# A change to a kernel

A Trainium2 kernel in raw Bass. Each change is traced through the code before it is run; then its result is given, and at the end why.

## The inputs

The reference program's inputs, by name, type and shape:

~~~text
L0_attn_x: float32 [2, 2048, 2048]
L0_attn_A_log: float32 [2048, 16]
L0_attn_D: float32 [2048]
L0_attn_x_proj_w: float32 [96, 2048]
L0_attn_dt_proj_w: float32 [2048, 64]
L0_attn_dt_proj_b: float32 [2048]
L0_ffn_W_res: float32 [16, 2048]
L0_ffn_W_pre: float32 [4, 2048]
L0_ffn_W_post: float32 [4, 2048]
L0_ffn_H_res_base: float32 [4, 4]
L0_ffn_H_pre_base: float32 [4]
L0_ffn_H_post_base: float32 [4]
L0_ffn_gate: float32 [1]
L0_ffn_W_branch: float32 [512, 512]
~~~

## The kernel

This version passes the check below. Parts that the changes do not touch are left out, as marked.

~~~python
from contextlib import ExitStack
import concourse.bass as bass
from concourse import mybir
F32 = mybir.dt.float32
ALU = mybir.AluOpType
ACT = mybir.ActivationFunctionType
AX = mybir.AxisListType
P = 128
BATCH, SEQ, D = 2, 2048, 2048
TOKENS = BATCH * SEQ
STREAMS = 4
W = D // STREAMS
KB = W // P
DT = D // P
TPR = P // STREAMS
Q = 4
GT = Q * TPR
G = 8
R = G * Q
BLOCKS = TOKENS // (G * GT)
GH = 2 * G
HALVES = TOKENS // (GH * GT)
RING = 4
S = 16
RANK = 64
NP = RANK + 2 * S
NL = 24
T = 512
CHUNKS = TOKENS // T
CPB = SEQ // T
LN_EPS = 1e-5
RMS_EPS = 1.1920929e-07
TAU_INV = 10.0
ITERS_PER_ABSORB = 7
ABSORBS = 7
ASKS = 6 + 2 * ABSORBS
STEPS = 22 + (6 * ITERS_PER_ABSORB - 1) * ABSORBS
EXP_AND_LN = "natural_log_exp_and_others"
ONE, TWO = 1, 2
C_IDENT = 0
C_HALF = C_IDENT + P
C_SEL = C_HALF + 8
C_STREAM = C_SEL + Q * P
C_TOKEN = C_STREAM + STREAMS
C_COLS = C_TOKEN + TPR
class Memory:
    def __init__(self, nc, ctx, tag):
        self.nc, self.ctx, self.tag = nc, ctx, tag
    def sb(self, name, shape):
        return self.ctx.enter_context(self.nc.sbuf_tensor(f"{self.tag}_{name}", shape, F32))
    def ps(self, name, shape):
        return self.ctx.enter_context(self.nc.psum_tensor(f"{self.tag}_{name}", shape, F32))
def signals(nc, ctx, tag, names, pairs=("stored",)):
    s = {n: ctx.enter_context(nc.semaphore(f"{tag}_{n}")) for n in names}
    for n in pairs:
        s[n] = [ctx.enter_context(nc.semaphore(f"{tag}_{n}{h}")) for h in range(2)]
    return s
class Chain:
    def __init__(self, eng, sem, base):
        self.eng, self.sem, self.base, self.steps = eng, sem, base, 0
    def done(self, ins):
        ins.then_inc(self.sem, 1)
        self.steps += 1
    def wait(self):
        self.eng.wait_ge(self.sem, self.base + self.steps)
    def then(self, ins):
        self.done(ins)
        self.wait()
def bcast(ap, shape):
    return ap.broadcast_to(shape)
def row_statistics(nc, e, m, s, rows, b, rms):
    V = nc.vector
    with e.Fori(0, G // 2, 1) as gg:
        for h in range(2):
            e.wait_ge(s["loaded"][h], 16 + (b * (G // 2) + gg + 1) * 16)
            for q in range(Q):
                r = (gg * 2 + h) * Q + q
                V.bn_stats(m.bn[:, bass.ds(r, 1), :], rows[:, bass.ds((b % 2) * R + r, 1), :]).then_inc(s["bn"], 1)
    e.wait_ge(s["bn"], b * R + R)
    c = Chain(e, s["stat"], b * (28 if rms else 20))
    c.done(V.tensor_tensor(m.mvc[:, 0, :], m.bn[:, :, 1], m.bn[:, :, 4], ALU.add))
    c.done(V.tensor_tensor(m.dev[:, :], m.bn[:, :, 1], m.bn[:, :, 4], ALU.subtract))
    c.then(V.tensor_tensor(m.dev2[:, :], m.bn[:, :, 2], m.bn[:, :, 5], ALU.add))
    c.then(V.tensor_tensor(m.dev[:, :], m.dev[:, :], m.dev[:, :], ALU.mult))
    c.then(V.scalar_tensor_tensor(m.mvc[:, 1, :], m.dev[:, :], W / 4, m.dev2[:, :], ALU.mult, ALU.add))
    c.done(V.transpose(m.mT[:, 0, :], m.mvc[:, 0, :]))
    c.then(V.transpose(m.mT[:, 1, :], m.mvc[:, 1, :]))
    mT = m.mT[:, 0, :].rearrange("p (t j) -> p t j", j=STREAMS)
    vT = m.mT[:, 1, :].rearrange("p (t j) -> p t j", j=STREAMS)
    dT = m.dT[:, :].rearrange("p (t j) -> p t j", j=STREAMS)
    mean, rstd, shift, ms, std = (m.tok[:, k, :] for k in range(5))
    c.then(V.tensor_reduce(m.sum8[:, :], mT, AX.X, ALU.add))
    c.done(V.tensor_scalar(mean, m.sum8[:, :], 1.0 / (2 * STREAMS), None, ALU.mult))
    c.then(V.tensor_scalar(m.t8[:, :], m.sum8[:, :], 1.0 / STREAMS, None, ALU.mult))
    c.then(V.tensor_tensor(dT, mT, bcast(m.t8[:, :].unsqueeze(2), [P, 8, STREAMS]), ALU.subtract))
    c.then(V.tensor_tensor(dT, dT, dT, ALU.mult))
    c.then(V.scalar_tensor_tensor(dT, dT, W / 4, vT, ALU.mult, ALU.add))
    c.then(V.tensor_reduce(m.var8[:, :], dT, AX.X, ALU.add))
    V.tensor_scalar(m.ve[:, :], m.var8[:, :], 1.0 / D, LN_EPS, ALU.mult, ALU.add).then_inc(s["ve"], 1)
    e.wait_ge(s["pow"], (b * 2 if rms else b) + 1)
    if rms:
        c.then(V.tensor_scalar(m.var8[:, :], m.var8[:, :], 1.0 / D, None, ALU.mult))
        c.then(V.tensor_tensor(m.t8[:, :], m.var8[:, :], m.pow1[:, :], ALU.mult))
        c.then(V.tensor_tensor(m.t8[:, :], m.t8[:, :], m.pow1[:, :], ALU.mult))
        V.tensor_scalar(m.msq[:, :], m.t8[:, :], RMS_EPS, None, ALU.add).then_inc(s["ve"], 1)
        e.wait_ge(s["pow"], b * 2 + 2)
        c.done(V.tensor_tensor(rstd, m.pow1[:, :], m.pow2[:, :], ALU.mult))
        c.then(V.tensor_tensor(ms, m.msq[:, :], m.pow2[:, :], ALU.mult))
        c.then(V.tensor_tensor(m.t8[:, :], m.ve[:, :], m.pow1[:, :], ALU.mult))
        c.then(V.tensor_tensor(std, m.t8[:, :], ms, ALU.mult))
    else:
        c.then(V.tensor_copy(rstd, m.pow1[:, :]))
    c.then(V.scalar_tensor_tensor(shift, mean, -1.0, rstd, ALU.mult, ALU.mult))
    n = 5 if rms else 3
    c.then(V.tensor_copy(m.tokx[:, 0:8 * n, :], bcast(
        m.tok[:, 0:n, :].rearrange("p a t -> p (a t)").unsqueeze(2), [P, 8 * n, STREAMS])))
    for k in range(n):
        ins = V.transpose(m.rowt[:, k, :], m.tokx[:, 8 * k:8 * k + 8, :].rearrange("p t j -> p (t j)"))
        c.then(ins) if k == n - 1 else c.done(ins)
    V.tensor_copy(m.row[:, 0:n, bass.ds(b * R, R)], m.rowt[:, 0:n, :]).then_inc(s["row"], 1)
    assert c.steps == (28 if rms else 20), c.steps
def normalise(nc, m, tile, r):
    return nc.scalar.activation(tile, tile, ACT.Identity, scale=m.row[:, 1, bass.ds(r, 1)],
                                bias=m.row[:, 2, bass.ds(r, 1)])
def load_groups(sp, s, rows, src):
    for h in range(2):
        sp.sem_inc(s["loaded"][h], 16)
    def load(n, h):
        sp.wait_ge(s["loaded"][h], (n // 2 + 1) * 16)
        sp.dma_start(rows[:, bass.ds((n % (2 * G)) * Q, Q), :],
                     rows_of(src, n)).then_inc(s["loaded"][h], 16)
# ... lines 132 to 134 left out
    with sp.Fori(G, BLOCKS * G // 2, 1) as i:
        for h in range(2):
            sp.wait_ge(s["tp_full"], (i * 2 + h - 2 * G + 1) * KB)
            load(i * 2 + h, h)
def rows_of(x, n):
    return x[bass.ts(n, Q * P), :].rearrange("(q p) c -> p q c", p=P)
# ... lines 141 to 153 left out
def pool_roots(nc, e, m, s, b, rms):
    e.wait_ge(s["ve"], (b * 2 if rms else b) + 1)
    nc.gpsimd.tensor_tensor(m.pow1[:, :], m.ve[:, :], m.minus_half, ALU.pow).then_inc(s["pow"], 1)
    if rms:
        e.wait_ge(s["ve"], b * 2 + 2)
        nc.gpsimd.tensor_tensor(m.pow2[:, :], m.msq[:, :], m.minus_half, ALU.pow).then_inc(s["pow"], 1)
def ffn_program(nc, tag, s, src, dst, consts, w_logit, base, gate, w_branch):
    with ExitStack() as ctx:
        m = Memory(nc, ctx, tag)
        V, A, PE, POOL = nc.vector, nc.scalar, nc.tensor, nc.gpsimd
        const = m.sb("const", [P, C_COLS])
# ... lines 165 to 172 left out
        xT = ring[:, 0:2 * Q, :].rearrange("p (h a) (b t) -> p h (a b) t", h=2, t=GT)
# ... lines 174 to 179 left out
        z, pr, tmp = (m.sb(n, [P, GH, 16]) for n in ("z", "pr", "tmp"))
        uv, luv = (m.sb(n, [P, 2, GH, 4]) for n in ("uv", "luv"))
        sm = m.sb("sm", [P, GH, 4])
# ... lines 183 to 203 left out
        def _(sp):
            sp.dma_start(const[:, :], consts).then_inc(s["const"], 16)
            sp.dma_start(wl[:, :, :], w_logit).then_inc(s["weights"], 16)
            sp.dma_start(wb[:, :, :], w_branch).then_inc(s["weights"], 16)
            sp.dma_start(base_b[:, :], base.partition_broadcast(P)).then_inc(s["weights"], 16)
            sp.dma_start(gate_b[:, :], gate.partition_broadcast(P)).then_inc(s["weights"], 16)
            load_groups(sp, s, xh, src)
            def load_again(n, h):
                sp.wait_ge(s["again"][h], (n // 2 + 1) * 16)
                sp.dma_start(ring[:, bass.ds((n % RING) * Q, Q), :],
                             rows_of(src, n)).then_inc(s["again"][h], 16)
            for h in range(2):
                sp.sem_inc(s["again"][h], 16)
            sp.wait_ge(s["logits"], TWO + HALVES * GH)
            for n in range(RING):
                load_again(n, n % 2)
            with sp.Fori(RING // 2, GH // 2, 1) as i:
                for h in range(2):
                    sp.wait_ge(s["stored"][h], (i - RING // 2) * 16 + 32)
                    load_again(i * 2 + h, h)
        def slot_rows(n):
            return (ring, (n % RING) * Q) if n < GH else (xh, (n - GH) * Q)
        @block.gpsimd
        def _(pool):
            pool.wait_ge(s["const"], 16)
            with pool.Fori(0, BLOCKS, 1) as b:
                pool_roots(nc, pool, m, s, b, True)
            def build_pre(n, h, half):
                pool.wait_ge(s["coef"], half + 1)
                pool.wait_ge(s["xp_full"], n + 1)
                POOL.tensor_tensor(
                    pre_blk[:, h, :, :], bcast(token_mask.unsqueeze(1), [P, Q, TPR]),
                    bcast(m5[:, :, bass.ds(n, 1), 4], [P, Q, TPR]), ALU.mult).then_inc(s["pre_blk"], 1)
            def build_mix(n, h):
                pool.wait_ge(s["blk_free"], n + 1)
                for q in range(Q):
                    POOL.tensor_tensor(
                        mix_blk[:, h, q, :, :], bcast(token_mask.unsqueeze(2), [P, TPR, 4]),
                        bcast(m5[:, q, bass.ds(n, 1), 0:4], [P, TPR, 4]),
                        ALU.mult).then_inc(s["mix_blk"], 1)
                POOL.tensor_tensor(
                    post_blk[:, h, :, :], bcast(ident.unsqueeze(2), [P, P, 4]),
                    bcast(h_post[:, bass.ds(n, 1), :], [P, P, 4]), ALU.mult).then_inc(s["post_blk"], 1)
            build_pre(0, 0, 0)
            for half in range(HALVES):
                with pool.Fori(half * GH // 2, (half + 1) * GH // 2 - 1, 1) as i:
                    for h in range(2):
                        build_pre(i * 2 + h + 1, 1 - h, half)
                        build_mix(i * 2 + h, h)
                end = (half + 1) * GH
                build_pre(end - 1, 1, half)
                build_mix(end - 2, 0)
                build_mix(end - 1, 1)
                if half + 1 < HALVES:
                    build_pre(end, 0, half + 1)
        @block.tensor
        def _(pe):
            pe.wait_ge(s["const"], 16)
            pe.wait_ge(s["weights"], 64)
            pe.sem_inc(s["logits"], TWO)
            pe.sem_inc(s["xp_full"], TWO)
            pe.sem_inc(s["y_full"], ONE)
            def logits(half):
                for g in range(GH + 1):
                    n = half * GH + g
                    if g < GH:
                        pe.wait_ge(s["norm"], n * Q + Q)
                        for k in range(KB):
                            pe.wait_ge(s["xT_in"], n * KB + k + 1)
                            for q in range(Q):
                                mm = PE.transpose(tp[k][:, q * P:(q + 1) * P],
                                                  xh[:, g * Q + q, k * P:(k + 1) * P], ident)
                            mm.then_inc(s["tp_full"], 1)
                    if g >= 1:
                        pe.wait_ge(s["xT_in"], KB + n * KB)
                        pe.wait_ge(s["lg_in"], n)
                        for d in range(DT):
                            mm = PE.matmul(lp[:, :], xT[:, (g - 1) % 2, d, :], wl[:, d, :],
                                           start=(d == 0), stop=(d == DT - 1))
                        mm.then_inc(s["logits"], 1)
            def coefficients_to_rows(half):
                pe.wait_ge(s["h5"], half + 1)
                for q in range(Q):
                    pe.wait_ge(s["rp_free"], half * Q + q + 1)
                    PE.matmul(rp[:, :], sel[:, q, :], h5[:, :, :, :].rearrange("p g i j -> p (g i j)"),
                              start=True, stop=True).then_inc(s["rp_full"], 1)
            def mix(half):
                def pre_mix(n):
                    rows, r = slot_rows(n)
                    if half == 0:
                        pe.wait_ge(s["norm_again"], n * Q + Q)
                    pe.wait_ge(s["pre_blk"], n + 1)
                    pe.wait_ge(s["xpT_in"], n + 1)
                    for k in range(KB):
                        for q in range(Q):
                            mm = PE.matmul(xp[:, k * GT + q * TPR:k * GT + (q + 1) * TPR],
                                           rows[:, r + q, k * P:(k + 1) * P], pre_blk[:, n % 2, q, :],
                                           start=True, stop=True)
                    mm.then_inc(s["xp_full"], 1)
                def branch(n):
                    pe.wait_ge(s["xpT_in"], ONE + n + 1)
                    pe.wait_ge(s["y_in"], n + 1)
                    for k in range(KB):
                        mm = PE.matmul(yp[:, :], xpT[:, k * GT:(k + 1) * GT], wb[:, k, :],
                                       start=(k == 0), stop=(k == KB - 1))
                    mm.then_inc(s["y_full"], 1)
                def mix_rows(n, q):
                    rows, r = slot_rows(n)
# ... lines 312 to 318 left out
                    PE.matmul(op[q % 2][:, :], post_blk[:, n % 2, q * TPR:(q + 1) * TPR, :]
                              .rearrange("p t i -> p (t i)"), y_sb[:, n % 2, :],
                              start=False, stop=True).then_inc(s["o_full"], 1)
                begin, end = half * GH, (half + 1) * GH
                pre_mix(begin)
# ... lines 324 to 339 left out
        def _(act):
            act.preload_act_table_set(EXP_AND_LN)
            act.wait_ge(s["weights"], 64)
            A.activation(ge[:, :], gate_b[:, :], ACT.Exp, scale=-1.0).then_inc(s["gate"], 1)
            act.sem_inc(s["xT_in"], KB)
# ... lines 345 to 349 left out
            act.sem_inc(s["stored"][0], 16)
            act.sem_inc(s["stored"][1], 16)
            def transposed(n, h):
                act.wait_ge(s["logits"], n + 1)
                for k in range(KB):
                    act.wait_ge(s["tp_full"], n * KB + k + 1)
                    A.activation(xT[:, h, k::KB, :],
                                 tp[k][:, :].rearrange("p (n j) -> p j n", j=STREAMS),
                                 ACT.Copy).then_inc(s["xT_in"], 1)
            def logits_in(n):
                act.wait_ge(s["logits"], TWO + n + 1)
                A.activation(lg[:, bass.ds(n, 1), :], lp[:, :].unsqueeze(1), ACT.Copy).then_inc(s["lg_in"], 1)
            def normalise_group(n):
                act.wait_ge(s["row"], n // G + 1)
                for q in range(Q):
                    normalise(nc, m, xh[:, bass.ds((n % GH) * Q + q, 1), :], n * Q + q).then_inc(s["norm"], 1)
            def pair(n, first=False, begin=False, end=False):
                if begin:
                    normalise_group(n)
# ... lines 369 to 378 left out
            def normalise_again(n, h):
                act.wait_ge(s["again"][h], 16 + (n // 2 + 1) * 16)
                for q in range(Q):
                    normalise(nc, m, ring[:, bass.ds((n % RING) * Q + q, 1), :],
                              n * Q + q).then_inc(s["norm_again"], 1)
            def softmax_functions(half):
                for i, (out, in_, f) in enumerate(
                        [(hp[:, :, :], hp[:, :, :], ACT.Exp)]
                        + [(tmp[:, :, :], z[:, :, :], ACT.Exp), (sm[:, :, :], sm[:, :, :], ACT.Ln)] * 2
                        + [(pr[:, :, :], z[:, :, :], ACT.Exp)]):
                    act.wait_ge(s["ask"], half * ASKS + i + 1)
                    A.activation(out, in_, f).then_inc(s["given"], 1)
            def absorb_functions(half, a):
                act.wait_ge(s["ask"], half * ASKS + 6 + a * 2 + 1)
                A.activation(luv[:, :, :, :], uv[:, :, :, :], ACT.Ln).then_inc(s["given"], 1)
                act.wait_ge(s["ask"], half * ASKS + 6 + a * 2 + 2)
                A.activation(pr[:, :, :], z[:, :, :], ACT.Exp).then_inc(s["given"], 1)
            def pre_mixed(n):
                act.wait_ge(s["xp_full"], TWO + n + 1)
                act.wait_ge(s["y_full"], n + 1)
                A.activation(xpT[:, :], xp[:, :], ACT.Copy).then_inc(s["xpT_in"], 1)
            def branched(n, h):
                act.wait_ge(s["y_full"], ONE + n + 1)
                A.activation(y_sb[:, h, :], yp[:, :], ACT.Copy).then_inc(s["y_in"], 1)
            def mixed(n, h, half, last=False, ahead=True):
                rows, r = (ring, (n % RING) * Q) if half == 0 else (xh, (n - GH) * Q)
                if half == 0 and ahead:
# ... lines 406 to 414 left out
                act.sem_inc(s["blk_free"], 1)
                act.wait_ge(s["o_out"], TWO + n * Q + Q)
                act.wait_ge(s["stored"][h], (n // 2 + 1) * 16)
                act.dma_start(rows_of(dst, n), rows[:, bass.ds(r, Q), :]).then_inc(s["stored"][h], 16)
            for b in range(BLOCKS // 2):
                pair(b * G, first=(b == 0), begin=True)
# ... lines 421 to 443 left out
                    mixed(a * 2 + h, h, 0)
                absorb_functions(1, a)
            mixed(GH - 2, 0, 0, ahead=False)
            mixed(GH - 1, 1, 0, last=True, ahead=False)
            pre_mixed(GH)
            branched(GH, 0)
            with act.Fori(GH // 2, GH - 1, 1) as i:
                for h in range(2):
                    mixed(i * 2 + h, h, 1)
            mixed(2 * GH - 2, 0, 1)
            mixed(2 * GH - 1, 1, 1, last=True)
            for h in range(2):
                act.wait_ge(s["stored"][h], 16 + 16 * GH)
        @block.vector
        def _(dve):
            dve.wait_ge(s["weights"], 64)
            dve.wait_ge(s["const"], 16)
            dve.sem_inc(s["rp_free"], ONE)
            c0 = Chain(dve, s["setup"], 0)
            dve.wait_ge(s["gate"], 1)
            c0.then(V.tensor_scalar(gs[:, :], ge[:, :], 1.0, None, ALU.add))
            c0.then(V.reciprocal(ge[:, :], gs[:, :]))
            c0.then(V.tensor_scalar(g_half[:, :], ge[:, :], 0.5, None, ALU.mult))
            c0.then(V.tensor_scalar(i_half[:, :], ge[:, :], -0.5, 0.5, ALU.mult, ALU.add))
            g4 = [P, GH, 4, 4]
            def by_row(t):
                return t[:, :, :].rearrange("p g (i j) -> p g i j", i=4)
            def by_col(t):
                return t[:, :, :].rearrange("p g (i j) -> p g j i", i=4)
            def over(v):
                return bcast(v.unsqueeze(3), g4)
            def weights_of(half):
                groups = slice(half * GH, (half + 1) * GH)
                c = Chain(dve, s["sink"], half * STEPS)
                asked = 0
                def ask(ins):
                    nonlocal asked
                    ins.then_inc(s["ask"], 1)
                    asked += 1
                    dve.wait_ge(s["given"], half * ASKS + asked)
                dve.wait_ge(s["lg_in"], ONE + (half + 1) * GH)
                lh = lg[:, groups, :]
                c.then(V.tensor_tensor(lh, lh, bcast(base_b[:, :].unsqueeze(1), [P, GH, NL]), ALU.add))
                pp = lg[:, groups, 16:24].rearrange("p g (s n) -> p g s n", s=2)
                hv = hp[:, :, :].rearrange("p (g s) n -> p g s n", s=2)
                c.then(V.tensor_reduce(hpm[:, :], pp, AX.X, ALU.max))
                ask(V.tensor_tensor(hv, pp, bcast(hpm[:, :].rearrange("p (g s) -> p g s", s=2)
                                                  .unsqueeze(3), [P, GH, 2, 4]), ALU.subtract))
                c.then(V.tensor_reduce(hpm[:, :], hp[:, :, :], AX.X, ALU.add))
                c.then(V.reciprocal(hpm[:, :], hpm[:, :]))
                c.then(V.tensor_tensor(hp[:, :, :], hp[:, :, :],
                                       bcast(hpm[:, :].unsqueeze(2), [P, 2 * GH, 4]), ALU.mult))
                c.then(V.tensor_scalar(z[:, :, :], lg[:, groups, 0:16], TAU_INV, None, ALU.mult))
                for view in (by_row, by_col):
                    c.then(V.tensor_reduce(sm[:, :, :], view(z), AX.X, ALU.max))
                    ask(V.tensor_tensor(view(z), view(z), over(sm[:, :, :]), ALU.subtract))
                    ask(V.tensor_reduce(sm[:, :, :], view(tmp), AX.X, ALU.add))
                    ins = V.tensor_tensor(view(z), view(z), over(sm[:, :, :]), ALU.subtract)
                    if view is by_row:
                        c.then(ins)
                ins.then_inc(s["ask"], 1)
                first = c.steps
                def absorb(a):
                    dve.wait_ge(s["given"], half * ASKS + 6 + a * 2)
                    ca = Chain(dve, s["sink"], half * STEPS + first + a * (6 * ITERS_PER_ABSORB - 1))
                    for i in range(ITERS_PER_ABSORB):
                        if i:
                            ca.then(V.tensor_tensor(by_row(tmp), by_row(pr),
                                                    bcast(uv[:, 1, :, :].unsqueeze(2), g4), ALU.mult))
                        ca.then(V.tensor_reduce(sm[:, :, :], by_row(tmp if i else pr), AX.X, ALU.add))
                        ca.then(V.reciprocal(uv[:, 0, :, :], sm[:, :, :]))
                        ca.then(V.tensor_tensor(by_row(tmp), by_row(pr), over(uv[:, 0, :, :]), ALU.mult))
                        ca.then(V.tensor_reduce(sm[:, :, :], by_col(tmp), AX.X, ALU.add))
                        ins = V.reciprocal(uv[:, 1, :, :], sm[:, :, :])
                        if i < ITERS_PER_ABSORB - 1:
                            ca.then(ins)
                    ins.then_inc(s["ask"], 1)
                    dve.wait_ge(s["given"], half * ASKS + 6 + a * 2 + 1)
                    ca.then(V.tensor_tensor(by_row(z), by_row(z), over(luv[:, 0, :, :]), ALU.add))
                    V.tensor_tensor(by_row(z), by_row(z), bcast(luv[:, 1, :, :].unsqueeze(2), g4),
                                    ALU.add).then_inc(s["ask"], 1)
                    assert ca.steps == 6 * ITERS_PER_ABSORB - 1, ca.steps
                if half == 0:
                    with dve.Fori(0, 2, 1) as a:
                        absorb(a)
                    row_statistics(nc, dve, m, s, xh, BLOCKS - 1, True)
                    with dve.Fori(2, ABSORBS, 1) as a:
                        absorb(a)
                else:
                    with dve.Fori(0, ABSORBS, 1) as a:
                        absorb(a)
                c.steps += (6 * ITERS_PER_ABSORB - 1) * ABSORBS
                dve.wait_ge(s["given"], half * ASKS + ASKS)
                c.done(V.tensor_copy(h5[:, :, 4, :], hv[:, :, 0, :]))
                c.done(V.tensor_scalar(h_post[:, groups, :], hv[:, :, 1, :], 0.5, None, ALU.mult))
                V.tensor_scalar(h5[:, :, 0:4, :].rearrange("p g i j -> p g (i j)"), pr[:, :, :],
                                g_half[:, 0:1], None, ALU.mult).then_inc(s["h5"], 1)
                for q in range(Q):
                    dve.wait_ge(s["rp_full"], half * Q + q + 1)
                    c.then(V.tensor_tensor(rep[:, :, :], rp[:, :].rearrange("p (n j) -> p n j", j=4),
                                           bcast(stream_mask.unsqueeze(1), [P, GH * 5, 4]), ALU.mult))
                    dve.sem_inc(s["rp_free"], 1)
                    c.then(V.tensor_reduce(m5[:, q, groups, :].rearrange("p g i -> p (g i)"),
                                           rep[:, :, :], AX.X, ALU.add))
                mh = m5[:, :, groups, :]
                ms = m.row[:, 3, half * GH * Q:(half + 1) * GH * Q]
                std = m.row[:, 4, half * GH * Q:(half + 1) * GH * Q]
                c.then(V.tensor_tensor(mh, mh, bcast(
                    ms.rearrange("p (g q) -> p q g", q=Q).unsqueeze(3), [P, Q, GH, 5]), ALU.mult))
                c.then(V.scalar_tensor_tensor(dsc[:, :], ms, i_half[:, 0:1], std, ALU.mult, ALU.add))
                c.then(V.tensor_tensor(dm[:, :, :, :],
                                       bcast(dsc[:, :].rearrange("p (g q) -> p q g", q=Q).unsqueeze(3), [P, Q, GH, 4]),
                                       bcast(stream_mask.unsqueeze(1).unsqueeze(1), [P, Q, GH, 4]), ALU.mult))
                mx = m5[:, :, groups, 0:4]
                V.tensor_tensor(mx, mx, dm[:, :, :, :], ALU.add).then_inc(s["coef"], 1)
                assert asked == 5 and c.steps == STEPS, (asked, c.steps)
            with dve.Fori(0, BLOCKS - 1, 1) as b:
# ... lines 561 to 563 left out
FFN_SIGNALS = ["const", "weights", "coef", "blk_free", "pre_blk", "mix_blk", "post_blk", "norm", "norm_again",
# ... lines 565 to 567 left out
def project_program(nc, tag, s, src, normed, projected, consts, w_proj):
    with ExitStack() as ctx:
        m = Memory(nc, ctx, tag)
        V, A, PE = nc.vector, nc.scalar, nc.tensor
        const = m.sb("const", [P, C_SEL])
# ... lines 573 to 576 left out
        wp = m.sb("wp", [P, DT, NP])
        CG = T // GT
        xT = m.sb("xT", [P, DT, 2, T])
        proj = m.sb("proj", [NP, T])
        tp = [m.ps(f"tp{i}", [P, W]) for i in range(4)]
        pp = [m.ps(f"pp{i}", [NP, T]) for i in range(2)]
        block = ctx.enter_context(nc.Block())
        FOUR = len(tp)
        @block.sync
        def _(sp):
            sp.dma_start(const[:, :], consts[:, 0:C_SEL]).then_inc(s["const"], 16)
            sp.dma_start(wp[:, :, :], w_proj).then_inc(s["weights"], 16)
            load_groups(sp, s, xh, src)
        @block.gpsimd
        def _(pool):
            pool.wait_ge(s["const"], 16)
            with pool.Fori(0, BLOCKS, 1) as b:
                pool_roots(nc, pool, m, s, b, False)
        @block.vector
        def _(dve):
            dve.wait_ge(s["const"], 16)
            with dve.Fori(0, BLOCKS, 1) as b:
                row_statistics(nc, dve, m, s, xh, b, False)
        @block.tensor
        def _(pe):
            pe.wait_ge(s["const"], 16)
            pe.wait_ge(s["weights"], 16)
            for b in range(BLOCKS):
                for g in range(G):
                    n = b * G + g
                    pe.wait_ge(s["norm"], n * Q + Q)
                    for k in range(KB):
                        pe.wait_ge(s["xT_in"], n * KB + k + 1)
                        for q in range(Q):
                            mm = PE.transpose(tp[k][:, q * P:(q + 1) * P],
                                              xh[:, (b % 2) * R + g * Q + q, k * P:(k + 1) * P], ident)
                        mm.then_inc(s["tp_full"], 1)
                    if g % CG == CG - 1:
                        c = n // CG
                        pe.wait_ge(s["xT_in"], FOUR + (n + 1) * KB)
                        pe.wait_ge(s["proj_in"], c + 1)
                        for d in range(DT):
                            mm = PE.matmul(pp[c % 2][:, :], wp[:, d, :], xT[:, d, c % 2, :],
                                           start=(d == 0), stop=(d == DT - 1))
                        mm.then_inc(s["proj_full"], 1)
        @block.scalar
        def _(act):
            act.sem_inc(s["xT_in"], FOUR)
            act.sem_inc(s["proj_in"], TWO)
            act.sem_inc(s["stored"][0], 16)
            act.sem_inc(s["stored"][0], 16)
            act.sem_inc(s["stored"][1], 16)
            def normalise_group(n):
                act.wait_ge(s["row"], n // G + 1)
                for q in range(Q):
                    normalise(nc, m, xh[:, bass.ds((n % (2 * G)) * Q + q, 1), :],
                              n * Q + q).then_inc(s["norm"], 1)
            with act.Fori(0, BLOCKS, 1) as b:
                normalise_group(b * G)
                normalise_group(b * G + 1)
                for h in range(2):
                    c = b * 2 + h
                    for g in range(CG):
                        n = c * CG + g
                        if h * CG + g + 2 < G:
                            normalise_group(n + 2)
                        for k in range(KB):
                            act.wait_ge(s["tp_full"], n * KB + k + 1)
                            if g == 0 and k == 0:
                                act.wait_ge(s["stored"][0], (c + 1) * 16)
                                act.wait_ge(s["proj_in"], c + 1)
                            A.activation(xT[:, k::KB, h, g * GT:(g + 1) * GT],
                                         tp[k][:, :].rearrange("p (n j) -> p j n", j=STREAMS),
                                         ACT.Copy).then_inc(s["xT_in"], 1)
                    act.wait_ge(s["xT_in"], FOUR + (c + 1) * CG * KB)
                    act.dma_start(normed[bass.ts(c, DT * P), :].rearrange("(d p) t -> p d t", p=P),
                                  xT[:, :, h, :]).then_inc(s["stored"][0], 16)
                    act.wait_ge(s["proj_full"], c + 1)
                    act.wait_ge(s["stored"][1], (c + 1) * 16)
                    A.activation(proj[:, :], pp[h][:, :], ACT.Copy).then_inc(s["proj_in"], 1)
                    act.wait_ge(s["proj_in"], TWO + c + 1)
                    act.dma_start(projected[:, bass.ts(c, T)], proj[:, :]).then_inc(s["stored"][1], 16)
            act.wait_ge(s["stored"][0], 32 + 16 * CHUNKS)
            act.wait_ge(s["stored"][1], 16 + 16 * CHUNKS)
PROJECT_SIGNALS = ["const", "weights", "norm", "tp_full", "xT_in", "proj_full", "proj_in",
                   "bn", "stat", "ve", "pow", "row"]
C_CHAN = S + 2
PE_STATES = (5, 10, 15)
DVE_STATES = tuple(n for n in range(S) if n not in PE_STATES)
NPE, NDVE = len(PE_STATES), len(DVE_STATES)
HSLOTS = 8
GSLOTS = 4
ASLOTS = 3
SCAN_CREDIT = 4
PIECE = 2 * S // (DT // 2)
B_LOADS = 16 * (S // PIECE)
C_LOADS = 16 * (1 + S // PIECE)
K = CHUNKS * DT
def scan_program(nc, tag, s, x_in, normed, projected, x_out, consts, channels, w_dt, keep):
    with ExitStack() as ctx:
        m = Memory(nc, ctx, tag)
        V, A, PE, POOL = nc.vector, nc.scalar, nc.tensor, nc.gpsimd
        ident = m.sb("ident", [P, P])
        keep_sb = m.sb("keep", [P, K])
        bc = m.sb("bc", [P, 2, 2 * S, T])
        dt_in = m.sb("dt_in", [RANK, 2, T])
        xn = m.sb("xn", [P, 2, T])
        x_blk = m.sb("x_blk", [P, 2, T // P, P])
        chan = m.sb("chan", [P, 2, C_CHAN])
# ... lines 686 to 709 left out
        def token_block(x, k):
            return x[bass.ds((k // DT) * T, T), bass.ds((k % DT) * P, P)].rearrange("(a p) c -> p a c", p=P)
        def ring_slot(n):
            return DVE_STATES.index(n) % ASLOTS
        def slot_used(k, n):
            i = DVE_STATES.index(n)
            last = DVE_STATES[i - ASLOTS] if i >= ASLOTS else max(
                v for v in DVE_STATES if ring_slot(v) == i) - S
            return SCAN_CREDIT + k * S + last + 1
        def pe_used(k, n):
            j = PE_STATES.index(n)
            return SCAN_CREDIT + k * S + (PE_STATES[j - 1] if j else PE_STATES[-1] - S) + 1
        @block.sync
        def _(sp):
            def load(k, h):
                sp.wait_ge(s["diag"], k + 1)
                sp.dma_start(chan[:, h, :], channels[bass.ts(k % DT, P), :]).then_inc(s["params"][h], 16)
                sp.dma_start(wdt[:, h, :], w_dt[bass.ts(k % DT, RANK), :]).then_inc(s["params"][h], 16)
                sp.wait_ge(s["skip"], k + 1)
                sp.dma_start(xn[:, h, :], normed[bass.ts(k, P), :]).then_inc(s["xn"][h], 16)
                sp.wait_ge(s["turned"], k + 1)
                sp.dma_start(x_blk[:, h, :, :], token_block(x_tok, k)).then_inc(s["x_blk"][h], 16)
            def load_dt_in(c):
                sp.dma_start(dt_in[:, bass.ds(c % 2, 1), :],
                             projected[0:RANK, bass.ts(c, T)].unsqueeze(1)).then_inc(s["chunk"], 16)
            def load_states(c, i, signal):
                sp.dma_start(bc[:, bass.ds(c % 2, 1), bass.ds(i * PIECE, PIECE), :],
                             projected[bass.ds(RANK + i * PIECE, PIECE), bass.ts(c, T)]
                             .unsqueeze(0).unsqueeze(0).partition_broadcast(P)).then_inc(signal, 16)
            sp.dma_start(ident[:, :], consts[:, C_IDENT:C_IDENT + P]).then_inc(s["const"], 16)
            sp.dma_start(keep_sb[:, :], keep).then_inc(s["const"], 16)
            load_dt_in(0)
            for i in range(DT // 2):
                load_states(0, i, s["b"] if i < DT // 4 else s["chunk"])
            with sp.Fori(0, CHUNKS - 1, 1) as c:
                for h in range(2):
                    load(c * DT + h, h)
                sp.wait_ge(s["b"], (c + 1) * B_LOADS)
                sp.wait_ge(s["chunk"], c * C_LOADS + C_LOADS)
                sp.wait_ge(s["scaled"], HSLOTS + c * DT * S)
                load_dt_in(c + 1)
                load_states(c + 1, 0, s["b"])
                for first, signal in ((1, s["b"]), (DT // 4, s["chunk"])):
                    with sp.Fori(first, DT // 4 * (1 if first == 1 else 2), 1) as i:
                        for h in range(2):
                            load(c * DT + i * 2 + h, h)
                        load_states(c + 1, i, signal)
            with sp.Fori(0, DT // 2, 1) as i:
                for h in range(2):
                    load((CHUNKS - 1) * DT + i * 2 + h, h)
        @block.scalar
        def _(act):
# ... lines 762 to 764 left out
            act.sem_inc(s["stored"][0], 16)
            act.sem_inc(s["stored"][1], 16)
            def softplus_abs(k, h):
                act.wait_ge(s["params"][h], (k // 2) * 32 + 32)
                A.activation(neg_a[:, h, :], chan[:, h, 0:S], ACT.Exp).then_inc(s["neg_a"], 1)
                act.wait_ge(s["dt_raw"], k + 1)
                act.wait_ge(s["neg_dt"], k + 1)
                A.activation(ln1p[:, :], dt_raw[:, :], ACT.Abs, bias=chan[:, h, S + 1:S + 2]).then_inc(s["soft"], 1)
            def softplus_relu(k, h):
                A.activation(rl[:, :], dt_raw[:, :], ACT.Relu, bias=chan[:, h, S + 1:S + 2]).then_inc(s["dt_read"], 1)
            def softplus_exp(k):
                act.wait_ge(s["soft"], k * 3 + 1)
                A.activation(ln1p[:, :], ln1p[:, :], ACT.Exp, scale=-1.0).then_inc(s["soft"], 1)
            def softplus_log(k):
                act.wait_ge(s["soft"], k * 3 + 2)
                A.activation(ln1p[:, :], ln1p[:, :], ACT.Ln, bias=1.0).then_inc(s["soft"], 1)
            def copy_u(k):
                act.wait_ge(s["u"], k + 1)
                act.wait_ge(s["u_turned"], k + 1)
                A.activation(u_sb[:, :], u[:, :], ACT.Copy).then_inc(s["u_in"], 1)
            def copy_turned_u(k):
                act.wait_ge(s["u_turned"], ONE + k + 1)
                act.wait_ge(s["bx_pe"], ONE + k * NPE)
                A.activation(u_time[:, :, :].rearrange("p a c -> p (a c)"), turned_u[:, :],
                             ACT.Copy).then_inc(s["u_time"], 1)
            def step(k, h, first=False, last=False):
                act.wait_ge(s["neg_a"], k + 1)
                act.wait_ge(s["neg_dt"], ONE + k + 1)
# ... lines 793 to 817 left out
            def copy_sum(k, h):
                act.wait_ge(s["summed"], GSLOTS + (k + 1) * S)
                act.wait_ge(s["turned"], TWO + k)
                A.activation(y_sb[:, :], acc[h][:, :], ACT.Copy).then_inc(s["y_in"], 1)
            def copy_turned(k, h):
                act.wait_ge(s["turned"], TWO + k + 1)
                act.wait_ge(s["stored"][h], (k // 2) * 16 + 16)
                A.activation(o_sb[:, h, :, :].rearrange("p a c -> p (a c)"), turned[:, :],
                             ACT.Copy).then_inc(s["turned_in"], 1)
                act.wait_ge(s["turned_in"], k + 1)
                act.dma_start(token_block(out_tok, k), o_sb[:, h, :, :]).then_inc(s["stored"][h], 16)
            softplus_abs(0, 0)
            softplus_relu(0, 0)
# ... lines 831 to 840 left out
            for h in range(2):
                act.wait_ge(s["stored"][h], 16 + 16 * K // 2)
        @block.vector
        def _(dve):
# ... lines 845 to 848 left out
            dve.sem_inc(s["diag"], TWO)
            dve.wait_ge(s["const"], 32)
            def make_neg_dt(k, h):
                dve.wait_ge(s["soft"], k * 3 + 3)
                dve.wait_ge(s["dt_read"], k + 1)
                V.scalar_tensor_tensor(neg_dt[:, h, :], rl[:, :], -1.0, ln1p[:, :],
                                       ALU.mult, ALU.subtract).then_inc(s["neg_dt"], 1)
                V.tensor_scalar(diag_d[:, h, :], ident[:, :], chan[:, h, S:S + 1], None,
                                ALU.mult).then_inc(s["diag"], 1)
            def make_u(k, h):
                dve.wait_ge(s["neg_dt"], ONE + k + 1)
                dve.wait_ge(s["xn"][h], (k // 2) * 16 + 16)
                dve.wait_ge(s["bx"], ONE + k * NDVE)
                V.scalar_tensor_tensor(u[:, :], neg_dt[:, h, :], -1.0, xn[:, h, :],
                                       ALU.mult, ALU.mult).then_inc(s["u"], 1)
            def step(k, h, first=False, last=False):
                slot = (k // DT) % 2
                def make_input(n):
                    dve.wait_ge(s["scan"], slot_used(k, n))
                    V.tensor_tensor(bx[:, ring_slot(n), :], u[:, :], bc[:, bass.ds(slot, 1), n, :]
                                    .rearrange("p a t -> p (a t)"), ALU.mult).then_inc(s["bx"], 1)
                def scan(n):
                    U = k * S + n
                    if n == 0:
                        dve.wait_ge(s["first"], k + 1)
                    if n == HSLOTS:
                        dve.wait_ge(s["state"], k * 2 + 2)
# ... lines 876 to 883 left out
                    V.tensor_tensor_scan(hs[:, n % HSLOTS, :], factor, addend,
                                         h_first[:, h, n:n + 1], ALU.mult, ALU.add).then_inc(s["scan"], 1)
                def save(k, half):
                    dve.wait_ge(s["scan"], SCAN_CREDIT + k * S + (half + 1) * HSLOTS)
                    V.tensor_scalar(h_last[:, bass.ds(k % DT, 1), half * HSLOTS:(half + 1) * HSLOTS],
                                    hs[:, :, T - 1].unsqueeze(1), 1.0, None, ALU.mult).then_inc(s["state"], 1)
                dve.wait_ge(s["b"], (k // DT + 1) * B_LOADS)
                dve.wait_ge(s["u_in"], ONE + k + 1)
# ... lines 892 to 896 left out
                V.tensor_scalar(h_first[:, h, :], h_last[:, bass.ds(k % DT, 1), :].rearrange("p a n -> p (a n)"),
                                keep_sb[:, bass.ds(k, 1)], None, ALU.mult).then_inc(s["first"], 1)
                for n in range(S):
                    if n >= 1 and n + 1 in DVE_STATES:
# ... lines 901 to 916 left out
        def _(pool):
            pool.sem_inc(s["scaled"], HSLOTS)
            pool.wait_ge(s["const"], 32)
            def make_b_diag(c):
                k = c * DT
                pool.wait_ge(s["b"], (c + 1) * B_LOADS)
                for j, n in enumerate(PE_STATES):
                    POOL.tensor_tensor(
                        b_diag[:, bass.ds((k // DT) % 2, 1), j, :, :].rearrange("p o a t -> p (o a) t"),
                        bc[:, bass.ds((k // DT) % 2, 1), n, :].rearrange("p o (a t) -> p (o a) t", t=P),
                        bcast(ident[:, :].unsqueeze(1), [P, T // P, P]), ALU.mult).then_inc(s["b_diag"], 1)
            def products(c, begin, end):
                with pool.Fori(begin // 2, end // 2, 1) as i:
                    for h in range(2):
                        k = c * DT + i * 2 + h
                        for n in range(S):
                            U = k * S + n
                            if h == 0 and n == 0:
                                pool.wait_ge(s["chunk"], (c + 1) * C_LOADS)
                            pool.wait_ge(s["summed"], U + 1)
                            pool.wait_ge(s["scan"], SCAN_CREDIT + U + 1)
                            POOL.tensor_tensor(ch[:, n % GSLOTS, :], hs[:, n % HSLOTS, :],
                                               bc[:, bass.ds((k // DT) % 2, 1), S + n, :]
                                               .rearrange("p a t -> p (a t)"), ALU.mult).then_inc(s["scaled"], 1)
            make_b_diag(0)
            with pool.Fori(0, CHUNKS - 1, 1) as c:
                products(c, 0, DT - 4)
                pool.wait_ge(s["bx_pe"], ONE + c * DT * NPE)
                make_b_diag(c + 1)
                products(c, DT - 4, DT)
            products(CHUNKS - 1, 0, DT)
        @block.tensor
        def _(pe):
# ... lines 950 to 953 left out
            pe.sem_inc(s["bx_pe"], ONE)
            pe.wait_ge(s["const"], 32)
            def raw_dt(k, h):
                pe.wait_ge(s["params"][h], (k // 2) * 32 + 32)
                pe.wait_ge(s["chunk"], (k // DT + 1) * C_LOADS)
                PE.matmul(dt_raw[:, :], wdt[:, h, :], dt_in[:, bass.ds((k // DT) % 2, 1), :]
                          .rearrange("p a t -> p (a t)"), start=True, stop=True).then_inc(s["dt_raw"], 1)
            def turn_u(k):
                pe.wait_ge(s["u_in"], ONE + k + 1)
                for a in range(T // P):
                    mm = PE.transpose(turned_u[:, a * P:(a + 1) * P], u_sb[:, a * P:(a + 1) * P], ident[:, :])
                mm.then_inc(s["u_turned"], 1)
            def make_input(k, n):
                pe.wait_ge(s["b_diag"], (k // DT + 1) * NPE)
                pe.wait_ge(s["u_time"], k + 1)
                pe.wait_ge(s["scan"], pe_used(k, n))
                for a in range(T // P):
                    mm = PE.matmul(bx_pe[:, a * P:(a + 1) * P], u_time[:, a, :],
                                   b_diag[:, bass.ds((k // DT) % 2, 1), PE_STATES.index(n), a, :]
                                   .rearrange("p o t -> p (o t)"), start=True, stop=True)
                mm.then_inc(s["bx_pe"], 1)
# ... lines 975 to 1023 left out
SCAN_SIGNALS = ["const", "chunk", "b", "b_diag", "u_in", "u_turned", "u_time", "bx_pe", "turned", "dt_read", "y_in", "turned_in", "neg_a", "dt_raw", "soft",
                "neg_dt", "scan", "decay", "state", "first", "skip", "diag", "bx", "u", "scaled", "summed"]
def build(nc, x, w_logit, base, gate, w_branch, w_proj, channels, w_dt, consts, keep, out):
    def scratch(name, shape):
        return nc.dram_tensor(name, shape, F32, kind="Internal").ap()
    x1, x2 = (scratch(n, [TOKENS * STREAMS, W]) for n in ("x1", "x2"))
    normed = scratch("normed", [K * P, T])
    projected = scratch("projected", [NP, TOKENS])
# ... lines 1032 to 1052 left out
def kernel(L0_attn_x, L0_attn_A_log, L0_attn_D, L0_attn_x_proj_w, L0_attn_dt_proj_w, L0_attn_dt_proj_b,
# ... lines 1054 to 1058 left out
    def tiles(w):
        return np.ascontiguousarray(w.T.reshape(-1, P, w.shape[0]).transpose(1, 0, 2))
# ... lines 1061 to 1076 left out
    aps = {n: nc.dram_tensor(f"{n}_dram", a.shape, F32, kind="ExternalInput").ap() for n, a in arrays.items()}
    out = nc.dram_tensor("out_dram", [TOKENS * STREAMS, W], F32, kind="ExternalOutput").ap()
# ... lines 1079 to 1082 left out
~~~

## The check

Each version is built for the chip and then run in the instruction-level simulator with its race detector on. The run must end, and the outputs must be finite and agree with the reference within bounds. A version can fail by a data race, a semaphore race, a deadlock, NaN or inf, wrong values, a read of memory that it has not written, or a refusal by the build. The simulator fills memory that was never written with NaN and refuses most reads of bytes that still belong to an earlier tile.

## Change 1, to the kernel above

~~~diff
--- before.py
+++ after.py
@@ -34,7 +34,8 @@
 ITERS_PER_ABSORB = 7
 ABSORBS = 7
 ASKS = 6 + 2 * ABSORBS
-STEPS = 22 + (6 * ITERS_PER_ABSORB - 1) * ABSORBS
+ABSORB_STEPS = 12 * ITERS_PER_ABSORB - 3
+STEPS = 22 + ABSORB_STEPS * ABSORBS
 EXP_AND_LN = "natural_log_exp_and_others"
 ONE, TWO = 1, 2
 C_IDENT = 0
@@ -66,6 +67,10 @@
     def then(self, ins):
         self.done(ins)
         self.wait()
+    def both(self, op):
+        for h in range(2):
+            self.eng.wait_ge(self.sem, self.base + self.steps - 1)
+            self.done(op(h))
 def bcast(ap, shape):
     return ap.broadcast_to(shape)
 def row_statistics(nc, e, m, s, rows, b, rms):
@@ -465,7 +470,9 @@
             c0.then(V.reciprocal(ge[:, :], gs[:, :]))
             c0.then(V.tensor_scalar(g_half[:, :], ge[:, :], 0.5, None, ALU.mult))
             c0.then(V.tensor_scalar(i_half[:, :], ge[:, :], -0.5, 0.5, ALU.mult, ALU.add))
-            g4 = [P, GH, 4, 4]
+            g4, g4_part = [P, GH, 4, 4], [P, GH // 2, 4, 4]
+            def part(h):
+                return slice(h * GH // 2, (h + 1) * GH // 2)
             def by_row(t):
                 return t[:, :, :].rearrange("p g (i j) -> p g i j", i=4)
             def by_col(t):
@@ -505,24 +512,29 @@
                 first = c.steps
                 def absorb(a):
                     dve.wait_ge(s["given"], half * ASKS + 6 + a * 2)
-                    ca = Chain(dve, s["sink"], half * STEPS + first + a * (6 * ITERS_PER_ABSORB - 1))
+                    ca = Chain(dve, s["sink"], half * STEPS + first + a * ABSORB_STEPS)
                     for i in range(ITERS_PER_ABSORB):
                         if i:
-                            ca.then(V.tensor_tensor(by_row(tmp), by_row(pr),
-                                                    bcast(uv[:, 1, :, :].unsqueeze(2), g4), ALU.mult))
-                        ca.then(V.tensor_reduce(sm[:, :, :], by_row(tmp if i else pr), AX.X, ALU.add))
-                        ca.then(V.reciprocal(uv[:, 0, :, :], sm[:, :, :]))
-                        ca.then(V.tensor_tensor(by_row(tmp), by_row(pr), over(uv[:, 0, :, :]), ALU.mult))
-                        ca.then(V.tensor_reduce(sm[:, :, :], by_col(tmp), AX.X, ALU.add))
-                        ins = V.reciprocal(uv[:, 1, :, :], sm[:, :, :])
+                            ca.both(lambda h: V.tensor_tensor(
+                                by_row(tmp)[:, part(h)], by_row(pr)[:, part(h)],
+                                bcast(uv[:, 1, part(h), :].unsqueeze(2), g4_part), ALU.mult))
+                        ca.both(lambda h: V.tensor_reduce(sm[:, part(h), :], by_row(tmp if i else pr)[:, part(h)],
+                                                          AX.X, ALU.add))
+                        ca.both(lambda h: V.reciprocal(uv[:, 0, part(h), :], sm[:, part(h), :]))
+                        ca.both(lambda h: V.tensor_tensor(
+                            by_row(tmp)[:, part(h)], by_row(pr)[:, part(h)],
+                            bcast(uv[:, 0, part(h), :].unsqueeze(3), g4_part), ALU.mult))
+                        ca.both(lambda h: V.tensor_reduce(sm[:, part(h), :], by_col(tmp)[:, part(h)],
+                                                          AX.X, ALU.add))
                         if i < ITERS_PER_ABSORB - 1:
-                            ca.then(ins)
-                    ins.then_inc(s["ask"], 1)
+                            ca.both(lambda h: V.reciprocal(uv[:, 1, part(h), :], sm[:, part(h), :]))
+                    ca.wait()
+                    V.reciprocal(uv[:, 1, :, :], sm[:, :, :]).then_inc(s["ask"], 1)
                     dve.wait_ge(s["given"], half * ASKS + 6 + a * 2 + 1)
                     ca.then(V.tensor_tensor(by_row(z), by_row(z), over(luv[:, 0, :, :]), ALU.add))
                     V.tensor_tensor(by_row(z), by_row(z), bcast(luv[:, 1, :, :].unsqueeze(2), g4),
                                     ALU.add).then_inc(s["ask"], 1)
-                    assert ca.steps == 6 * ITERS_PER_ABSORB - 1, ca.steps
+                    assert ca.steps == ABSORB_STEPS, ca.steps
                 if half == 0:
                     with dve.Fori(0, 2, 1) as a:
                         absorb(a)
@@ -532,7 +544,7 @@
                 else:
                     with dve.Fori(0, ABSORBS, 1) as a:
                         absorb(a)
-                c.steps += (6 * ITERS_PER_ABSORB - 1) * ABSORBS
+                c.steps += ABSORB_STEPS * ABSORBS
                 dve.wait_ge(s["given"], half * ASKS + ASKS)
                 c.done(V.tensor_copy(h5[:, :, 4, :], hv[:, :, 0, :]))
                 c.done(V.tensor_scalar(h_post[:, groups, :], hv[:, :, 1, :], 0.5, None, ALU.mult))
@@ -601,6 +613,13 @@
         def _(pe):
             pe.wait_ge(s["const"], 16)
             pe.wait_ge(s["weights"], 16)
+            def project_chunk(c):
+                pe.wait_ge(s["xT_in"], FOUR + (c + 1) * CG * KB)
+                pe.wait_ge(s["proj_in"], c + 1)
+                for d in range(DT):
+                    mm = PE.matmul(pp[c % 2][:, :], wp[:, d, :], xT[:, d, c % 2, :],
+                                   start=(d == 0), stop=(d == DT - 1))
+                mm.then_inc(s["proj_full"], 1)
             for b in range(BLOCKS):
                 for g in range(G):
                     n = b * G + g
@@ -611,14 +630,9 @@
                             mm = PE.transpose(tp[k][:, q * P:(q + 1) * P],
                                               xh[:, (b % 2) * R + g * Q + q, k * P:(k + 1) * P], ident)
                         mm.then_inc(s["tp_full"], 1)
-                    if g % CG == CG - 1:
-                        c = n // CG
-                        pe.wait_ge(s["xT_in"], FOUR + (n + 1) * KB)
-                        pe.wait_ge(s["proj_in"], c + 1)
-                        for d in range(DT):
-                            mm = PE.matmul(pp[c % 2][:, :], wp[:, d, :], xT[:, d, c % 2, :],
-                                           start=(d == 0), stop=(d == DT - 1))
-                        mm.then_inc(s["proj_full"], 1)
+                    if g % CG == 0 and n:
+                        project_chunk(n // CG - 1)
+            project_chunk(CHUNKS - 1)
         @block.scalar
         def _(act):
             act.sem_inc(s["xT_in"], FOUR)
@@ -631,7 +645,13 @@
                 for q in range(Q):
                     normalise(nc, m, xh[:, bass.ds((n % (2 * G)) * Q + q, 1), :],
                               n * Q + q).then_inc(s["norm"], 1)
-            with act.Fori(0, BLOCKS, 1) as b:
+            def projected_chunk(c, h):
+                act.wait_ge(s["proj_full"], c + 1)
+                act.wait_ge(s["stored"][1], (c + 1) * 16)
+                A.activation(proj[:, :], pp[h][:, :], ACT.Copy).then_inc(s["proj_in"], 1)
+                act.wait_ge(s["proj_in"], TWO + c + 1)
+                act.dma_start(projected[:, bass.ts(c, T)], proj[:, :]).then_inc(s["stored"][1], 16)
+            def block_of_chunks(b, first=False):
                 normalise_group(b * G)
                 normalise_group(b * G + 1)
                 for h in range(2):
@@ -648,14 +668,15 @@
                             A.activation(xT[:, k::KB, h, g * GT:(g + 1) * GT],
                                          tp[k][:, :].rearrange("p (n j) -> p j n", j=STREAMS),
                                          ACT.Copy).then_inc(s["xT_in"], 1)
+                        if g == 2 and not (first and h == 0):
+                            projected_chunk(c - 1, 1 - h)
                     act.wait_ge(s["xT_in"], FOUR + (c + 1) * CG * KB)
                     act.dma_start(normed[bass.ts(c, DT * P), :].rearrange("(d p) t -> p d t", p=P),
                                   xT[:, :, h, :]).then_inc(s["stored"][0], 16)
-                    act.wait_ge(s["proj_full"], c + 1)
-                    act.wait_ge(s["stored"][1], (c + 1) * 16)
-                    A.activation(proj[:, :], pp[h][:, :], ACT.Copy).then_inc(s["proj_in"], 1)
-                    act.wait_ge(s["proj_in"], TWO + c + 1)
-                    act.dma_start(projected[:, bass.ts(c, T)], proj[:, :]).then_inc(s["stored"][1], 16)
+            block_of_chunks(0, first=True)
+            with act.Fori(1, BLOCKS, 1) as b:
+                block_of_chunks(b)
+            projected_chunk(CHUNKS - 1, 1)
             act.wait_ge(s["stored"][0], 32 + 16 * CHUNKS)
             act.wait_ge(s["stored"][1], 16 + 16 * CHUNKS)
 PROJECT_SIGNALS = ["const", "weights", "norm", "tp_full", "xT_in", "proj_full", "proj_in",
~~~

### Trace

1. The diff, hunk by hunk.
 - Constants: `ABSORB_STEPS = 12 * ITERS_PER_ABSORB - 3` = 81; `STEPS` = 22 + 567 = 589 (semaphore `sink`).
 - `Chain.both`: two operations, each behind a wait one below the issued count.
 - `g4_part`, `part(h)`: group halves 0:8 and 8:16 (GH = 16).
 - `absorb`: the `tmp`, `sm`, `uv` operations are split in halves; the last reciprocal stays whole, behind `ca.wait()`.
 - `c.steps += ABSORB_STEPS * ABSORBS`.
 - Project, tensor engine: the matmul of chunk c moves behind the transposes of the next chunk's first group (`pp`, `xT`, `proj_full`).
 - Project, ScalarE: `projected_chunk(c - 1, 1 - h)` runs at g == 2 of chunk c; block 0 is peeled; chunk 7 follows the loop.

2. Count of `absorb`. Trip i = 0: reduce, reciprocal, multiply, reduce, reciprocal = 5 `both` = 10 steps. Trips 1 to 5: 6 each = 12, together 60. Trip 6: 5 = 10. The sum is 80, plus `ca.then` for z = 81. `assert ca.steps == ABSORB_STEPS` holds. The outer chain still takes its own 22 steps, so 22 + 81*7 = 589 meets `c.steps == STEPS`.

3. Is the weaker wait enough for read-after-write? The Trainium skill (VectorE page) says the DRAIN does not make a same-engine read-after-write safe, so the semaphore must. Operation number s (counted from 0) waits for `base + s - 1`, so operations 0 to s-2 are done and only s-1 may be in flight. Half h of a stage depends on half h of the stage before, number s-2. Example: i = 0, reciprocal h = 0 is number 2 and waits base+1; reduce h = 0 is number 0, done. Reciprocal h = 1 is number 3 and waits base+2; reduce h = 1 is number 1, done. Middle trip: number 10 (i = 1, multiply h = 0) reads `uv[:, 1, 0:8]` from number 8 and waits base+9. All covered.

4. What can the one unfinished operation touch? For h = 0 it is h = 1 of the previous stage; for h = 1 it is h = 0 of the same stage. In both cases it has the other half. `sm` halves are groups 0:8 and 8:16, contiguous 128-byte ranges per partition. `tmp` halves are 512 bytes each, and `by_col` permutes only inside a group. `uv[:, 0, part(h), :]` and `uv[:, 1, part(h), :]` are disjoint between halves as well. Write-after-read on `sm`: the second reduce overwrites a half whose last reader, the reciprocal, lies two stages back. On `tmp`: the multiply of trip i overwrites what the column reduce read, also two stages back. No overlap.

5. Entry to `absorb`: number 0 waits only base-1. Is anything before it open? `first` = 6 + 2 + 1 = 9, all from `c.then`, each already waited for. The last subtraction of z signals `ask`, ScalarE answers, and `wait_ge(s["given"], half * ASKS + 6 + a * 2)` covers it and the new `pr`. For a = 1 the preceding reciprocal reading all of `sm` signalled `ask` 6+1, and its `given` was waited for. The wait value for half 0, a = 0 is 8, positive.

6. Exit: `ca.wait()` stands at base+80, so both `sm` halves are complete before the whole reciprocal. It signals `ask`; `Ln` reads full `uv`. Before that Ln, both halves of `uv[:, 0]` are done as earlier steps. `pr` is overwritten by `Exp` only after the z update's `ask`; its DVE readers were finished at base+80. Ask numbering is unchanged.

7. Shapes: `uv[:, 1, part(h), :].unsqueeze(2)` is [P,8,1,4] and `unsqueeze(3)` on row 0 is [P,8,4,1]; both broadcast to `g4_part` [P,8,4,4]. Reduces give [P,8,4]. The lambdas run at once, so `i` is current. All operands stay in SBUF from partition 0. Lagging self-waits meet increments of one engine, which the Trainium skill calls strict FIFO for VectorE, so no other increment can stand in.

8. Project sizes: CG = 4, KB = 4, CHUNKS = 8, n = 0..31. `if g % CG == 0 and n` fires at n = 4, 8, ..., 28 for chunks 0..6; the last call does 7. Every chunk is projected once, in order.

9. Can the later matmul read overwritten `xT`? Chunk c uses slot c%2, next written for chunk c+2. ScalarE's g == 0 wait there is `proj_in >= c+3`; with two credits this means copies of chunks 0..c are done, and each copy waited on `proj_full`. For c = 0: chunk 2 waits 3, met only after `projected_chunk(0)` in chunk 1. Closed by `act.wait_ge(s["proj_in"], c + 1)`.

10. The removed blocking wait now lets ScalarE write slot c%2 while the matmul reads the other slot. `xT[:, k::KB, h, ...]` strides across the other slot's address range but names no byte of it. The old kernel already let the `normed` DMA of one slot run beside these writes, the same strided interleave. Disjoint bytes.

11. PSUM: the copy in chunk c reads `pp[1 - h]`, and (c-1)%2 = 1-h since c = 2b+h. The tensor engine's next projection writes `pp[h]`; project(c+1) on the same bank waits `proj_in >= c+2`, i.e. chunk c-1 copied. Each `pp` and `tp` tile is 2 KiB per partition, one bank, so six different banks. Chunk 7 uses `pp[1]`, as passed.

12. Deadlock? Chunk 1: ScalarE at g == 2 waits `proj_full >= 1`. The matmul of chunk 0 needs transposes of n = 4 (normalised at g == 2 of chunk 0, `xT_in` 17..20 from group 3), `xT_in >= 20` and `proj_in >= 1`. All precede ScalarE's wait. Chunk 2 (b = 1): n = 8 needs `normalise_group(8)`, issued at block start without needing project(1). Its row statistics need loads 8..15, present at the start. Block 2's loads wait for transposes of groups 0..7, already finished. Chunk 7: project(6) at n = 28 needs `proj_in >= 7`, chunks 0..4, done. Project(7) needs 8, chunks 0..5, done at g == 2 of chunk 6. No cycle.

13. Stores. `stored[1]` in `projected_chunk(c-1)` waits c*16 = 16 + 16(c-1), every earlier store, so `proj` is free and no increment is ambiguous. `stored[0]` at chunk 2 waits 48 with normed stores 0 and 1 possibly both in flight. The DMA page of the Trainium skill warns that such a shared semaphore can fill early. Does the change create this? Old order: store 0, store 1, then the wait for 48, with no wait on store 0 between. New order on this semaphore is identical; what disappears is only a wait on projected store 0, which counts another semaphore and by the DMA page does not order store 0. The exposure existed in the version that passes. Final waits are 32+128 and 16+128, equal to the totals.

14. Forecast. Nothing found fails. The riskiest new access is the reduced wait in `both`, closed by `self.base + self.steps - 1` against a dependency two steps back on disjoint halves; second is the `xT` overlap, closed by `proj_in >= c + 1`. A small remainder lies in the two normed stores sharing one semaphore. The version should pass.

Verdict before the run: it passes the check (chance of passing: 90 in 100).

### Result

The version failed with a semaphore race.

~~~text
SemaphoreRace: Activation (I-8063) waits for semaphore $188 project_stored0 >= 48, which can be met by Activation (I-7707) (incremented it to 48) and also by Activation (I-7758) (incremented it to 64): on hardware the wait may pass after either.
~~~

## Trying a fix

`project_stored0` is `s["stored"][0]`, which counts the `normed` stores. Two credits make 32; store 0 (I-7707) brings 48 and store 1 (I-7758) 64. At g == 0 of chunk 2, I-8063 waits for `(c + 1) * 16` = 48 while both may be in flight, so early increments of store 1 can replace missing ones of store 0, and `xT` slot 0 may be overwritten too soon. Step 13 raised this and dismissed it. Formerly chunk 1 waited for `stored[1]` 32, projected store 0, issued behind `normed` store 0; probably that ordered it. Moving `projected_chunk` to g == 2 puts that wait after I-8063. Repair must order store c - 1 before store c; a wait at the issue does it for every chunk without another semaphore. `stored[1]` already waits so.

~~~diff
--- before.py
+++ after.py
@@ -672,4 +672,5 @@
                             projected_chunk(c - 1, 1 - h)
                     act.wait_ge(s["xT_in"], FOUR + (c + 1) * CG * KB)
+                    act.wait_ge(s["stored"][0], (c + 2) * 16)
                     act.dma_start(normed[bass.ts(c, DT * P), :].rearrange("(d p) t -> p d t", p=P),
                                   xT[:, :, h, :]).then_inc(s["stored"][0], 16)
~~~

Before store c the semaphore's total is 32 + 16c, exactly the new wait's `(c + 2) * 16`; chunk 0 meets it with the two credits. Store 1 then follows all of store 0, so the 48 cannot be filled by the wrong store. The last total stays 160, and each wait concerns an already issued store, so no cycle arises. The delayed projection and copies remain. The main risk is a second fault hidden by this message, perhaps in the lagging `sink` waits. Chance of passing: 88 in 100.

The patched version passed the check.

The run confirms that the checker accepts the order the added wait supplies; the patched version was not run on a chip. Since store c starts only when every earlier `normed` store is complete, the patch cures the fault. It gives up the overlap of two `normed` stores and leaves the g == 0 wait on `stored[0]` already met. Why the old order satisfied the checker remains a likely reading. The try's "Repair must order store c - 1 before store c" is too strong: a semaphore for each `xT` slot, or a wait before g == 0 that proves store c - 2 complete, would also do.

## Why change 1 failed

The deciding rule: increments not counted by a wait are safe when ordered after the wait, or after those it counted. In change 1 those of `normed` store 1 are ordered after neither: the store is issued before the wait for 48, and nothing waits for store 0 before it. Before change 1 the counted ones were already known complete, through the projected store's wait; that the checker credits this is likely.

A chip would be exposed too (not run). The DMA page says two DMAs in flight on one semaphore let the wait pass early. Eight engines finishing both stores give 16 while eight still read slot 0, which `A.activation(xT[:, k::KB, h, ...` then overwrites.

The trace in hindsight. Step 13 found the pair and the rule, then dismissed them: "New order on this semaphore is identical", and the lost wait "by the DMA page does not order store 0". The page's warning concerns a later k = 1 DMA. Here NP = 64 + 32 = 96 partitions, which the page lists as k = 16, and the normed store has 128, also 16. Each engine's increment is a strongly ordered write, landing after that engine's earlier writes across queues, so the full count of projected store 0 does cover normed store 0. "The exposure existed in the version that passes" is therefore false. Listing ScalarE's order would have shown it: before, normed 1, wait projected 0, wait 48; after, normed 1, wait 48, and only later wait projected 0. Every later chunk loses the same cover, since the wait for projected store c-2 now follows the `xT` wait of chunk c. Step 14 repeats the error by calling this a small remainder.

To carry over. When a change delays or removes a wait, check whether it was what proved the counted increments complete before a wait on a semaphore that another unfinished instruction can also raise. Where that proof runs through a later DMA, work out k for both DMAs before affirming or denying the order.
